# A change to a kernel

A Trainium2 kernel in raw Bass. Each change is traced through the code before it is run; then its result is given, and at the end why.

## The inputs

From the reference program:

~~~python
kernel_name = 'mk_xattn_ffn_d1_seqx_r2_bac3b0'
~~~

The reference program's inputs, by name, type and shape:

~~~text
x: float32 [8, 512, 512]
ctx_1024: float32 [8, 512, 512]
L0_xattn_W_proj: float32 [512, 512]
L0_xattn_b_proj: float32 [512]
L0_ffn_wf: float32 [512, 512]
L0_ffn_uf: float32 [512, 512]
L0_ffn_bf: float32 [512]
L0_ffn_wi: float32 [512, 512]
L0_ffn_ui: float32 [512, 512]
L0_ffn_bi: float32 [512]
L0_ffn_wc: float32 [512, 512]
L0_ffn_uc: float32 [512, 512]
L0_ffn_bc: float32 [512]
L0_ffn_wo: float32 [512, 512]
L0_ffn_uo: float32 [512, 512]
L0_ffn_bo: float32 [512]
L0_ffn_in_c: float32 [512]
~~~

## The kernel

This version passes the check below.

~~~python
from contextlib import ExitStack
import concourse.bass as bass
from concourse import mybir
F32 = mybir.dt.float32
F32R = mybir.dt.float32r
ALU = mybir.AluOpType
ACT = mybir.ActivationFunctionType
P = 128
HEAD = 32
HPG = P // HEAD
WINDOW = 64
KEYS = P + 2 * WINDOW
EPS = 1e-5
NEG = -3.0e38
DMA = 16
def bass_xattn_ffn(nc, x, ctx_rows, ctx_t, w_proj, b_proj, w_gates, u_gates, biases, w_out, u_out, b_out, in_c,
                   out, x1_dram, x2t_dram):
    B, T, D = x.shape
    TT = T // P
    G = D // P
    SCALE = float(HEAD) ** -0.5
    NG = 3
    UNITS = NG * G
    TILES = B * TT
    SLOTS = TILES * G
    ALL_UNITS = B * UNITS
    KSTEPS = 2 * G
    KEY0 = [min(max(P * t - WINDOW, 0), T - KEYS) for t in range(TT)]
    MASK0 = [WINDOW + KEY0[t] - (P * t - WINDOW) for t in range(TT)]
    MASKW = KEYS + 2 * WINDOW
    FIRST_CELL = G * TT + 3
    OWN_BANKS = FIRST_CELL + 1
    XR = 4
    PAIR = 2
    chunks = [(gt, u, k) for gt in range(NG) for u in range(2) for k in range(0, G, PAIR)]
    NCH = len(chunks)
    cell_order = [(u, k) for u in range(2) for k in range(G)]
    cell_order += [(u, G + k) for u in range(2) for k in range(G)]
    cell_order += [(u, k) for u in range(2, UNITS - 1) for k in range(KSTEPS)]
    cell_order += [(UNITS - 1, G + k) for k in range(G)] + [(UNITS - 1, k) for k in range(G)]
    state_read = max(j for j, (_, part) in enumerate(cell_order) if part >= G)
    first_of = {u: min(j for j, (v, _) in enumerate(cell_order) if v == u) for u in range(UNITS)}
    last_of = {u: max(j for j, (v, _) in enumerate(cell_order) if v == u) for u in range(UNITS)}
    products = [(b, j) for b in range(B) for j in range(len(cell_order))]
    PER_SLOT = len(cell_order) // (TT * G)
    steps = []
    cells_done = 0
    gates_due = []
    def cells(n):
        nonlocal cells_done
        for b, j in products[cells_done:cells_done + n]:
            u, _ = cell_order[j]
            steps.append(("cell", (b, j)))
            if j == last_of[u]:
                steps.append(("gate", UNITS * b + u))
                gates_due.append(("blend", UNITS * b + u))
                if u == UNITS - 1:
                    gates_due.append(("state", G * b + G - 1))
            if j == state_read:
                gates_due.extend(("state", G * b + m) for m in range(G - 1))
        cells_done += min(n, len(products) - cells_done)
    def gates():
        while gates_due:
            steps.append(gates_due.pop(0))
    def tile_steps(kind, i):
        if 0 <= i < TILES:
            steps.append((kind, i))
    steps += [("load_x", 0), ("load_k", 0), ("load_bias", 0), ("load_x", 1), ("load_v", 0), ("load_x", 2)]
    steps += [("load_k", 1), ("load_v", 1), ("load_consts", 0)]
    steps += [("ln1", 0), ("ln1b", 0), ("bias", 0), ("query", 0), ("ln1", 1)]
    steps += [("score", 0), ("score", 1), ("exp", 0), ("recip", 0)]
    n = 0
    while cells_done < len(products):
        i, s = n // G, n % G
        if n < NCH:
            steps.append(("load_w", n))
        if s == 0:
            tile_steps("mult", i - 1)
        if n < SLOTS:
            steps.append(("turn", n))
        if n > FIRST_CELL:
            cells(2)
        if n + 2 < SLOTS:
            steps.append(("score", n + 2))
        if n + 1 < SLOTS:
            steps.append(("exp", n + 1))
        if n < SLOTS:
            steps.append(("value", n))
        gates()
        if n + 1 < SLOTS:
            steps.append(("recip", n + 1))
        if s == 0:
            tile_steps("ln1b", i + 1)
            tile_steps("bias", i + 1)
            tile_steps("proj", i - 1)
            tile_steps("resid", i - 1)
            tile_steps("load_k", i + 2)
            tile_steps("load_v", i + 1) if i > 0 else None
        if s == 1:
            tile_steps("stat2", i - 1)
            tile_steps("query", i + 1)
            tile_steps("ln2b", i - 1)
        if s == 2:
            tile_steps("turn2", i - 1)
            tile_steps("load_x", i + 3)
            tile_steps("ln1", i + 2)
        if s == 3:
            tile_steps("spread", i)
        if 1 <= n <= NCH:
            steps.append(("split", n - 1))
        for phase in range(3):
            if phase * G < n <= phase * G + G:
                steps.append((("state_set", "state_high", "state_low")[phase], n - phase * G - 1))
        if n >= FIRST_CELL:
            cells(PER_SLOT - 2)
        n += 1
        if n == SLOTS + G:
            steps.append(("load_out", 0))
    gates()
    RING = 8
    items = [(B - 1, 0), (B - 2, 0)] + [("base", t) for t in range(TT)]
    items += [(B - 1, t) for t in range(1, TT)] + [(B - 2, t) for t in range(1, TT)]
    items += [(b, t) for b in range(B - 3, -1, -1) for t in range(TT)]
    emptied = [j for j, it in enumerate(items) if it[0] == "base"] + [j for j, it in enumerate(items) if it[0] != "base"]
    empty_at = {j: r for r, j in enumerate(emptied)}
    outs = [items[j] for j in emptied[TT:]]
    X1_RING = 4 + 2 * G
    H_RING = 6
    with ExitStack() as ctx:
        def sb(name, shape, dt):
            return ctx.enter_context(nc.sbuf_tensor(name, shape, dt))
        def pb(name):
            return ctx.enter_context(nc.psum_tensor(name, [P, 512], F32))
        def sem(name):
            return ctx.enter_context(nc.semaphore(name))
        gate_w = sb("gate_w", [P, NG, 2, 2, G, D], F32R)
        state = sb("state", [P, G, T], F32)
        with nc.sbuf_tensor("early_w", [P, 2 * G, D], F32) as early_w:
            raw_w = [early_w[:, k:k + PAIR, :] for k in range(0, 2 * G, PAIR)]
        RAW = len(raw_w)
        x2t_odd = sb("x2t_odd", [P, 2, G, T], F32R)
        x2t_even = sb("x2t_even", [P, 2, G, T], F32R)
        x2t = [x2t_even, x2t_odd]
        state_hi = sb("state_hi", [P, G, T], F32R)
        state_lo = sb("state_lo", [P, G, T], F32R)
        wp = sb("wp", [P, G, D], F32)
        xr = sb("xr", [P, XR, D], F32)
        xn = sb("xn", [P, D], F32)
        x2 = sb("x2", [P, D], F32)
        queries = sb("queries", [P, 2, G, P], F32)
        keys = sb("keys", [P, 2, G, KEYS], F32)
        values = sb("values", [P, 2, 2, D], F32)
        probs = sb("probs", [P, 2, HPG, KEYS], F32)
        probs_t = sb("probs_t", [P, 2 * HPG, P], F32)
        recip = sb("recip", [P, G, P], F32)
        attn = sb("attn", [P, G, P], F32)
        gate = sb("gate", [P, 2, T], F32)
        mask = sb("mask", [P, MASKW], F32)
        ident = sb("ident", [P, P], F32)
        bp_row = sb("bp_row", [P, D], F32)
        rowmin = sb("rowmin", [P, 2, HPG], F32)
        rowsum = sb("rowsum", [P, 2, G, HPG], F32)
        invsum = sb("invsum", [P, 2, G, HPG], F32)
        bias = sb("bias", [P, NG, G], F32)
        c0 = sb("c0", [P, G], F32)
        half = sb("half", [P, 1], F32)
        st1 = sb("st1", [P, 2, 6], F32)
        mv1 = sb("mv1", [P, 2, 2], F32)
        ve1 = sb("ve1", [P, 2], F32)
        rs1 = sb("rs1", [P, 2], F32)
        st2 = sb("st2", [P, 2, 6], F32)
        mv2 = sb("mv2", [P, 2, 2], F32)
        ve2 = sb("ve2", [P, 2], F32)
        rs2 = sb("rs2", [P, 2], F32)
        ps_a = [pb(f"ps_a{h}") for h in range(HPG)]
        ps_v = pb("ps_v")
        ps_m = pb("ps_m")
        ps_g = [pb("ps_g0"), pb("ps_g1")]
        x_in = [sem(f"x_in{r}") for r in range(XR)]
        k_in = [sem("k_in0"), sem("k_in1")]
        v_in = [sem("v_in0"), sem("v_in1")]
        w_in = [sem(f"w_in{c}") for c in range(NCH)]
        const_in = sem("const_in"); bp_in = sem("bp_in"); wp_in = sem("wp_in")
        x1_out = [sem(f"x1_out{r}") for r in range(XR)]
        x2t_out = [sem("x2t_out0"), sem("x2t_out1")]
        raw_in = sem("raw_in"); bo_in = sem("bo_in")
        x2t_in = {b: sem(f"x2t_in{b}") for b in range(B - 2)}
        x1_in = [sem(f"x1_in{r}") for r in range(X1_RING)]
        stored = [sem(f"stored{r}") for r in range(H_RING)]
        consts = sem("consts"); rstd1 = sem("rstd1"); rstd2 = sem("rstd2"); xr_ready = sem("xr_ready")
        w_lo = sem("w_lo"); summed = sem("summed")
        stat1 = sem("stat1"); aggr1 = sem("aggr1"); var1 = sem("var1"); ln1 = sem("ln1")
        masked = sem("masked"); inverted = sem("inverted"); inv = sem("inv"); turned_b = sem("turned_b")
        attn_t = sem("attn_t"); x1_done = sem("x1_done")
        stat2 = sem("stat2"); aggr2 = sem("aggr2"); var2 = sem("var2"); x2_done = sem("x2_done"); x2_lo = sem("x2_lo")
        in_gate = sem("in_gate"); kept = sem("kept"); cell = sem("cell"); c_lo = sem("c_lo")
        bias_half = sem("bias_half"); c_set = sem("c_set"); c_init = sem("c_init")
        out_lo = sem("out_lo"); emptied_ps = sem("emptied_ps"); last_summed = sem("last_summed")
        q_ready = sem("q_ready"); expd = sem("expd"); turned_a = sem("turned_a"); recip_out = sem("recip_out")
        x2_hi = sem("x2_hi"); w_hi = sem("w_hi"); gated = sem("gated"); c_hi = sem("c_hi")
        out_hi = sem("out_hi"); tanhed = sem("tanhed")
        q_turned = sem("q_turned"); scored = sem("scored"); turned = sem("turned"); valued = sem("valued")
        spread = sem("spread"); projected = sem("projected"); state_used = sem("state_used")
        x2_turned = sem("x2_turned"); gate_sum = sem("gate_sum")
        out_sum = sem("out_sum")
        raw_wo = keys[:, :, :, :].rearrange("p a g k -> p (a g k)").rearrange("p (k n) -> p k n", n=D)
        raw_uo = values[:, :, :, :].rearrange("p a c n -> p (a c) n")
        wo_hi, wo_lo = gate_w[:, 0, 0, 0], gate_w[:, 0, 0, 1]
        uo_hi, uo_lo = gate_w[:, 0, 1, 0], gate_w[:, 0, 1, 1]
        base = state
        probs_rows = probs[:, :, :, :].rearrange("p a h k -> p (a h k)").rearrange("p (r n) -> p r n", n=D)
        x1_ring = [probs_rows[:, r, :] for r in range(4)]
        x1_ring += [raw_wo[:, k, :] for k in range(G)] + [raw_uo[:, k, :] for k in range(G)]
        h_ring = [probs_t[:, HPG * r:HPG * (r + 1), :].rearrange("p a q -> p (a q)") for r in range(2)]
        h_ring += [xr[:, r, :] for r in range(XR)]
        x2t_home = {B - 1: x2t[(B - 1) % 2], B - 2: x2t[B % 2]}
        for r, b in enumerate(range(B - 3, 1, -1)):
            x2t_home[b] = gate_w[:, 1 + r // 2, r % 2]
        x2t_home[1] = x2t_home[B - 1]
        x2t_home[0] = x2t_home[B - 2]
        ps_turn = [ps_g if n < OWN_BANKS else ps_a for n in range(SLOTS)]
        ps_ring = ps_a + [ps_v, ps_m] + ps_g
        block = ctx.enter_context(nc.Block())
        def need(eng, s, n):
            if n > 0:
                eng.wait_ge(s, n)
        @block.sync
        def _(sp):
            x_rows = x.rearrange("b (t p) n -> (b t) p n", p=P)
            x1_rows = x1_dram.rearrange("b (t p) n -> (b t) p n", p=P)
            out_rows = out.rearrange("b (t p) n -> (b t) p n", p=P)
            k_cols = ctx_t.rearrange("b (g p) k -> b p g k", p=P)
            def load_x1(first, last):
                for o in range(first, last):
                    b, t = outs[o]
                    sp.dma_start(x1_ring[o % X1_RING], x1_rows[TT * b + t]).then_inc(x1_in[o % X1_RING], DMA)
            for kind, i in steps:
                b, t = (i // TT, i % TT) if isinstance(i, int) else (0, 0)
                if kind == "load_x":
                    need(sp, x1_out[i % XR], DMA * (i // XR))
                    need(sp, x2_done, i - XR + 1)
                    sp.dma_start(xr[:, i % XR, :], x_rows[i]).then_inc(x_in[i % XR], DMA)
                if kind == "load_bias":
                    sp.dma_start(bp_row[:, :], b_proj.partition_broadcast(P)).then_inc(bp_in, DMA)
                if kind == "load_consts":
                    sp.dma_start(c0[:, :], in_c).then_inc(const_in, DMA)
                    for gt in range(NG):
                        sp.dma_start(bias[:, gt, :], biases[gt]).then_inc(const_in, DMA)
                if kind == "load_k":
                    need(sp, scored, G * (i - 1))
                    sp.dma_start(keys[:, i % 2], k_cols[b, :, :, KEY0[t]:KEY0[t] + KEYS]).then_inc(k_in[i % 2], DMA)
                if kind == "load_v":
                    need(sp, valued, G * (i - 1))
                    rows = ctx_rows[b, KEY0[t]:KEY0[t] + KEYS, :].rearrange("(c p) n -> p c n", p=P)
                    sp.dma_start(values[:, i % 2], rows).then_inc(v_in[i % 2], DMA)
                    if i == 1:
                        sp.dma_start(wp[:, :, :], w_proj.rearrange("(k p) n -> p k n", p=P)).then_inc(wp_in, DMA)
                if kind == "load_w":
                    gt, u, k = chunks[i]
                    rows = (u_gates if u else w_gates)[gt][k * P:(k + PAIR) * P, :]
                    need(sp, w_lo, PAIR * (i - RAW + 1))
                    sp.dma_start(raw_w[i % RAW], rows.rearrange("(k p) n -> p k n", p=P)).then_inc(w_in[i], DMA)
                if kind == "ln2b":
                    sp.wait_ge(x1_done, i + 1)
                    sp.dma_start(x1_rows[i], xr[:, i % XR, :]).then_inc(x1_out[i % XR], DMA)
                if kind == "turn2" and b < B - 2:
                    sp.wait_ge(x2_lo, i + 1)
                    sp.dma_start(x2t_dram[b, :, :, :, t * P:(t + 1) * P],
                                 x2t[b % 2][:, :, :, t * P:(t + 1) * P].bitcast(F32)).then_inc(x2t_out[b % 2], DMA)
                if kind == "load_out":
                    sp.wait_ge(scored, SLOTS)
                    sp.wait_ge(valued, SLOTS)
                    sp.dma_start(raw_wo, w_out.rearrange("(k p) n -> p k n", p=P)).then_inc(raw_in, DMA)
                    sp.dma_start(raw_uo, u_out.rearrange("(k p) n -> p k n", p=P)).then_inc(raw_in, DMA)
                    sp.wait_ge(xr_ready, TILES)
                    sp.dma_start(bp_row[:, :], b_out.partition_broadcast(P)).then_inc(bo_in, DMA)
                    sp.wait_ge(turned, 2 * SLOTS)
                    for r in range(XR):
                        sp.wait_ge(x1_out[r], DMA * (TILES // XR))
                    load_x1(0, 4)
            def reload(b):
                for part in range(2):
                    sp.dma_start(x2t_home[b][:, part].bitcast(F32), x2t_dram[b, :, part]).then_inc(x2t_in[b], DMA)
            for r in range(2):
                sp.wait_ge(x2t_out[r], DMA * TT * (B // 2 - 1))
            sp.wait_ge(gate_sum, ALL_UNITS - 1)
            reload(B - 3)
            sp.wait_ge(out_lo, 2 * G)
            load_x1(4, 8)
            reload(B - 4)
            load_x1(8, X1_RING)
            sp.wait_ge(gate_sum, ALL_UNITS)
            reload(B - 5)
            reload(B - 6)
            for o, (b, t) in enumerate(outs):
                if o >= X1_RING:
                    sp.wait_ge(summed, o - X1_RING + 1)
                    load_x1(o, o + 1)
                if o >= 1:
                    b, t = outs[o - 1]
                    sp.wait_ge(summed, o)
                    sp.dma_start(out_rows[TT * b + t], h_ring[(o - 1) % H_RING]).then_inc(stored[(o - 1) % H_RING], DMA)
                if o == 2 * TT + 1:
                    sp.wait_ge(out_sum, 3 * TT)
                    reload(1)
                    reload(0)
            last = len(outs) - 1
            b, t = outs[last]
            sp.wait_ge(last_summed, 1)
            sp.dma_start(out_rows[TT * b + t], h_ring[last % H_RING]).then_inc(stored[last % H_RING], DMA)
            for r in range(H_RING):
                sp.wait_ge(stored[r], DMA * len(range(r, len(outs), H_RING)))
        @block.gpsimd
        def _(pool):
            pool.memset(ident[:, :], 0.0).then_inc(consts, 1)
            pool.memset(mask[:, :], 0.0).then_inc(consts, 1)
            pool.memset(half[:, :], -0.5).then_inc(consts, 1)
            pool.wait_ge(consts, 3)
            pool.affine_select(out=ident[:, :], in_=ident[:, :], compare_op=ALU.not_equal, fill=1.0,
                               base=0, pattern=[[-1, P]], channel_multiplier=1).then_inc(consts, 1)
            pool.affine_select(out=mask[:, :], in_=mask[:, :], compare_op=ALU.is_ge, fill=NEG,
                               base=-WINDOW, pattern=[[1, MASKW]], channel_multiplier=-1).then_inc(consts, 1)
            pool.wait_ge(consts, 5)
            pool.affine_select(out=mask[:, :], in_=mask[:, :], compare_op=ALU.is_ge, fill=NEG,
                               base=3 * WINDOW, pattern=[[-1, MASKW]], channel_multiplier=1).then_inc(consts, 1)
            for kind, i in steps:
                if kind == "ln1":
                    pool.wait_ge(var1, i + 1)
                    pool.tensor_tensor(rs1[:, i % 2:i % 2 + 1], ve1[:, i % 2:i % 2 + 1], half[:, :], ALU.pow)\
                        .then_inc(rstd1, 1)
                if kind == "bias":
                    pool.wait_ge(ln1, i + 1)
                    if i == 0:
                        pool.wait_ge(bp_in, DMA)
                    pool.tensor_tensor(xr[:, i % XR, :], xr[:, i % XR, :], bp_row[:, :], ALU.add).then_inc(xr_ready, 1)
                if kind == "split":
                    gt, u, k0 = chunks[i]
                    for k in range(k0, k0 + PAIR):
                        pool.wait_ge(w_hi, PAIR * i + k - k0 + 1)
                        pool.tensor_tensor(gate_w[:, gt, u, 1, k, :], raw_w[i % RAW][:, k - k0, :],
                                           gate_w[:, gt, u, 0, k, :].bitcast(F32), ALU.subtract).then_inc(w_lo, 1)
                if kind == "stat2":
                    pool.wait_ge(var2, i + 1)
                    pool.tensor_tensor(rs2[:, i % 2:i % 2 + 1], ve2[:, i % 2:i % 2 + 1], half[:, :], ALU.pow)\
                        .then_inc(rstd2, 1)
            for o in range(len(outs) - 1):
                pool.wait_ge(tanhed, o + 1)
                pool.wait_ge(x1_in[o % X1_RING], DMA * (o // X1_RING + 1))
                row = h_ring[o % H_RING]
                pool.tensor_tensor(row, row, x1_ring[o % X1_RING], ALU.add).then_inc(summed, 1)
        @block.tensor
        def _(pe):
            def product(ps, lhs, rhs, start, stop):
                pe.matmul(ps, lhs[0], rhs[0], start=start, stop=False)
                pe.matmul(ps, lhs[0], rhs[1], start=False, stop=False)
                return pe.matmul(ps, lhs[1], rhs[0], start=False, stop=stop)
            pe.wait_ge(consts, 4)
            for kind, i in steps:
                if kind == "query":
                    pe.wait_ge(ln1, i + 1)
                    need(pe, q_ready, i)
                    need(pe, x1_done, i - 1)
                    for g in range(G):
                        mm = pe.transpose(ps_m[:, g * P:(g + 1) * P], xn[:, g * P:(g + 1) * P], ident[:, :])
                    mm.then_inc(q_turned, 1)
                if kind == "score":
                    tile, g = i // G, i % G
                    if g == 0:
                        pe.wait_ge(k_in[tile % 2], DMA * (tile // 2 + 1))
                        pe.wait_ge(q_ready, tile + 1)
                    need(pe, masked, HPG * i)
                    if i - 2 >= OWN_BANKS:
                        pe.wait_ge(turned_a, i - 1)
                        pe.wait_ge(turned_b, i - 1)
                    for h in range(HPG):
                        rows = slice(HEAD * h, HEAD * (h + 1))
                        mm = pe.matmul(ps_a[h][:, 0:KEYS], queries[rows, tile % 2, g, :], keys[rows, tile % 2, g, :],
                                       start=True, stop=True)
                    mm.then_inc(scored, 1)
                if kind == "turn":
                    if i >= OWN_BANKS:
                        pe.wait_ge(masked, HPG * min(i + 2, SLOTS))
                    else:
                        need(pe, turned_a, i)
                        need(pe, turned_b, i)
                    for h in range(HPG):
                        pe.wait_ge(expd, HPG * i + h + 1)
                        for c in range(2):
                            at_ = ((h % 2) * 2 + c) * P
                            mm = pe.transpose(ps_turn[i][h // 2][:, at_:at_ + P], probs[:, i % 2, h, c * P:(c + 1) * P],
                                              ident[:, :])
                        if h % 2 == 1:
                            mm.then_inc(turned, 1)
                if kind == "value":
                    tile, g = i // G, i % G
                    pe.wait_ge(turned_a, i + 1)
                    pe.wait_ge(turned_b, i + 1)
                    if g == 0:
                        pe.wait_ge(v_in[tile % 2], DMA * (tile // 2 + 1))
                        need(pe, attn_t, tile)
                    for c in range(2):
                        for h in range(HPG):
                            mm = pe.matmul(ps_v[HEAD * h:HEAD * (h + 1), g * P:(g + 1) * P],
                                           values[:, tile % 2, c, g * P + HEAD * h:g * P + HEAD * (h + 1)],
                                           probs_t[:, 2 * h + c, :], start=(c == 0), stop=(c == 1))
                    mm.then_inc(valued, 1)
                if kind == "spread":
                    pe.wait_ge(inv, G * (i + 1))
                    need(pe, q_ready, min(i + 2, TILES))
                    need(pe, x2_lo, i)
                    for g in range(G):
                        mm = pe.transpose(ps_m[:, g * P:(g + 1) * P], recip[:, g, :], ident[:, :])
                    mm.then_inc(spread, 1)
                if kind == "proj":
                    if i == 0:
                        pe.wait_ge(wp_in, DMA)
                    pe.wait_ge(attn_t, i + 1)
                    for k in range(G):
                        mm = pe.matmul(ps_m[:, :], attn[:, k, :], wp[:, k, :], start=(k == 0), stop=(k == G - 1))
                    mm.then_inc(projected, 1)
                if kind == "turn2":
                    pe.wait_ge(x2_done, i + 1)
                    need(pe, q_ready, min(i + 3, TILES))
                    for k in range(G):
                        mm = pe.transpose(ps_m[:, k * P:(k + 1) * P], x2[:, k * P:(k + 1) * P], ident[:, :])
                    mm.then_inc(x2_turned, 1)
                if kind == "cell":
                    b, j = i
                    u, part = cell_order[j]
                    m, gt, k = u // NG, u % NG, part % G
                    if j == 0:
                        pe.wait_ge(w_lo, PAIR * NCH)
                        pe.wait_ge(turned_a, OWN_BANKS)
                        pe.wait_ge(turned_b, OWN_BANKS)
                        pe.wait_ge(x2_lo, TT * (b + 1))
                    if j == first_of[u]:
                        need(pe, gated, UNITS * b + u - 1)
                    if u == 0 and part >= G:
                        pe.wait_ge(c_lo, G * b + k + 1)
                    if part < G:
                        moving = (x2t[b % 2][:, 0, k, :], x2t[b % 2][:, 1, k, :])
                    else:
                        moving = (state_hi[:, k, :], state_lo[:, k, :])
                    w = gate_w[:, gt, part // G, :, k, m * P:(m + 1) * P]
                    mm = product(ps_g[u % 2][:, :], (w[:, 0, :], w[:, 1, :]), moving, j == first_of[u], j == last_of[u])
                    if j == last_of[u]:
                        mm.then_inc(gate_sum, 1)
                    if j == state_read:
                        mm.then_inc(state_used, 1)
            for j, (b, t) in enumerate(items):
                ps = ps_ring[j % RING]
                if j == 0:
                    pe.wait_ge(out_lo, G)
                if j == 2:
                    pe.wait_ge(out_lo, 2 * G)
                    pe.wait_ge(c_lo, G * (B + 1))
                if j == RING - 2:
                    pe.wait_ge(gated, ALL_UNITS)
                if j >= RING:
                    pe.wait_ge(emptied_ps, empty_at[j - RING] + 1)
                if b != "base" and b < B - 2:
                    pe.wait_ge(x2t_in[b], 2 * DMA)
                cols = slice(t * P, (t + 1) * P)
                for k in range(G):
                    if b == "base":
                        mm = product(ps[:, :], (state_hi[:, k, cols], state_lo[:, k, cols]),
                                     (uo_hi[:, k, :], uo_lo[:, k, :]), k == 0, k == G - 1)
                    else:
                        mm = product(ps[:, :], (x2t_home[b][:, 0, k, cols], x2t_home[b][:, 1, k, cols]),
                                     (wo_hi[:, k, :], wo_lo[:, k, :]), k == 0, k == G - 1)
                mm.then_inc(out_sum, 1)
        @block.scalar
        def _(act):
            for kind, i in steps:
                if kind == "query":
                    act.wait_ge(q_turned, i + 1)
                    need(act, scored, G * (i - 1))
                    act.activation(queries[:, i % 2], ps_m[:, :].rearrange("p (g q) -> p g q", g=G), ACT.Copy)\
                       .then_inc(q_ready, 1)
                if kind == "exp":
                    need(act, inverted, i - 2 * G + 1)
                    for h in range(HPG):
                        act.wait_ge(masked, HPG * i + h + 1)
                        row = probs[:, i % 2, h, :]
                        act.activation(row, row, ACT.Exp, bias=rowmin[:, i % 2, h:h + 1], scale=-1.0,
                                       accum_out=rowsum[:, i // G % 2, i % G, h:h + 1]).then_inc(expd, 1)
                if kind == "turn":
                    act.wait_ge(turned, 2 * i + 1)
                    need(act, valued, i)
                    act.activation(probs_t[:, 0:HPG, :], ps_turn[i][0][:, :].rearrange("p (a q) -> p a q", a=HPG), ACT.Copy)\
                       .then_inc(turned_a, 1)
                if kind == "spread":
                    act.wait_ge(spread, i + 1)
                    need(act, projected, i)
                    act.activation(attn[:, :, :], ps_m[:, :].rearrange("p (g q) -> p g q", g=G), ACT.Copy)\
                       .then_inc(recip_out, 1)
                if kind == "turn2":
                    b, t = i // TT, i % TT
                    act.wait_ge(x2_turned, i + 1)
                    if t == 0 and b >= 2:
                        act.wait_ge(gate_sum, UNITS * (b - 1))
                        act.wait_ge(x2t_out[b % 2], DMA * TT * (b // 2))
                    act.activation(x2t[b % 2][:, 0, :, t * P:(t + 1) * P], ps_m[:, :].rearrange("p (k q) -> p k q", k=G),
                                   ACT.Copy).then_inc(x2_hi, 1)
                if kind == "split":
                    gt, u, k0 = chunks[i]
                    act.wait_ge(w_in[i], DMA)
                    for k in range(k0, k0 + PAIR):
                        act.activation(gate_w[:, gt, u, 0, k, :], raw_w[i % RAW][:, k - k0, :], ACT.Copy)\
                           .then_inc(w_hi, 1)
                if kind == "state_high":
                    act.wait_ge(c_init, i + 1)
                    act.activation(state_hi[:, i, :], state[:, i, :], ACT.Copy, scale=0.5).then_inc(c_hi, 1)
                if kind == "gate":
                    b, m, gt = i // UNITS, i % UNITS // NG, i % NG
                    act.wait_ge(gate_sum, i + 1)
                    if i == 0:
                        act.wait_ge(bias_half, 1)
                    if gt == 2:
                        act.wait_ge(in_gate, G * b + m + 1)
                    else:
                        need(act, cell, G * b + m)
                    act.activation(gate[:, min(gt, 1), :], ps_g[i % 2][:, :], ACT.Tanh, bias=bias[:, gt, m:m + 1],
                                   scale=1.0 if gt == 0 else 0.5).then_inc(gated, 1)
                    if i == ALL_UNITS - 3:
                        act.wait_ge(raw_in, 2 * DMA)
                        for k in range(2 * G):
                            hi, raw = (wo_hi, raw_wo) if k < G else (uo_hi, raw_uo)
                            act.activation(hi[:, k % G, :], raw[:, k % G, :], ACT.Copy).then_inc(out_hi, 1)
                if kind == "state":
                    b, m = i // G, i % G
                    act.wait_ge(state_used, b + 1)
                    act.wait_ge(cell, i + 1)
                    act.activation(state_hi[:, m, :], state[:, m, :], ACT.Copy, scale=0.5).then_inc(c_hi, 1)
            for o in range(len(outs)):
                row = h_ring[o % H_RING]
                act.wait_ge(emptied_ps, TT + o + 1)
                act.activation(row, row, ACT.Tanh).then_inc(tanhed, 1)
        @block.vector
        def _(dve):
            for m in range(G):
                dve.memset(state[:, m, :], 0.0).then_inc(c_set, 1)
            dve.wait_ge(consts, 6)
            for kind, i in steps:
                if kind == "ln1":
                    r = i % 2
                    dve.wait_ge(x_in[i % XR], DMA * (i // XR + 1))
                    dve.bn_stats(st1[:, r, :], xr[:, i % XR, :]).then_inc(stat1, 1)
                    dve.wait_ge(stat1, i + 1)
                    dve.bn_aggr(mv1[:, r, :], st1[:, r, :]).then_inc(aggr1, 1)
                    dve.wait_ge(aggr1, i + 1)
                    need(dve, rstd1, i - 1)
                    dve.tensor_scalar(ve1[:, r:r + 1], mv1[:, r, 1:2], EPS, None, ALU.add).then_inc(var1, 1)
                if kind == "ln1b":
                    r = i % 2
                    dve.wait_ge(rstd1, i + 1)
                    need(dve, q_turned, i)
                    dve.tensor_scalar(xn[:, :], xr[:, i % XR, :], mv1[:, r, 0:1], rs1[:, r:r + 1],
                                      ALU.subtract, ALU.mult).then_inc(ln1, 1)
                if kind == "score":
                    t = i // G % TT
                    dve.wait_ge(scored, i + 1)
                    need(dve, expd, HPG * (i - 1))
                    for h in range(HPG):
                        dve.tensor_tensor_reduce(probs[:, i % 2, h, :], ps_a[h][:, 0:KEYS],
                                                 mask[:, MASK0[t]:MASK0[t] + KEYS], -SCALE, -NEG, ALU.add, ALU.min,
                                                 rowmin[:, i % 2, h:h + 1]).then_inc(masked, 1)
                if kind == "recip":
                    r, g = i // G % 2, i % G
                    dve.wait_ge(expd, HPG * (i + 1))
                    dve.reciprocal(invsum[:, r, g, :], rowsum[:, r, g, :]).then_inc(inverted, 1)
                    dve.wait_ge(inverted, i + 1)
                    need(dve, spread, i // G)
                    dve.tensor_copy(recip[:, g, :].rearrange("p (h d) -> p h d", h=HPG),
                                    invsum[:, r, g, :].unsqueeze(2).to_broadcast([P, HPG, HEAD])).then_inc(inv, 1)
                if kind == "turn":
                    dve.wait_ge(turned, 2 * i + 2)
                    need(dve, valued, i)
                    dve.tensor_copy(probs_t[:, HPG:2 * HPG, :], ps_turn[i][1][:, :].rearrange("p (a q) -> p a q", a=HPG))\
                       .then_inc(turned_b, 1)
                if kind == "mult":
                    dve.wait_ge(recip_out, i + 1)
                    dve.wait_ge(valued, G * (i + 1))
                    rows = attn[:, :, :].rearrange("p g q -> p (g q)")
                    dve.tensor_tensor(rows, ps_v[:, :], rows, ALU.mult).then_inc(attn_t, 1)
                if kind == "resid":
                    row = xr[:, i % XR, :]
                    dve.wait_ge(projected, i + 1)
                    dve.wait_ge(xr_ready, i + 1)
                    dve.tensor_tensor(row, ps_m[:, :], row, ALU.add).then_inc(x1_done, 1)
                if kind == "stat2":
                    r = i % 2
                    row = xr[:, i % XR, :]
                    dve.wait_ge(x1_done, i + 1)
                    dve.bn_stats(st2[:, r, :], row).then_inc(stat2, 1)
                    dve.wait_ge(stat2, i + 1)
                    dve.bn_aggr(mv2[:, r, :], st2[:, r, :]).then_inc(aggr2, 1)
                    dve.wait_ge(aggr2, i + 1)
                    need(dve, rstd2, i - 1)
                    dve.tensor_scalar(ve2[:, r:r + 1], mv2[:, r, 1:2], EPS, None, ALU.add).then_inc(var2, 1)
                if kind == "ln2b":
                    r = i % 2
                    dve.wait_ge(rstd2, i + 1)
                    need(dve, x2_turned, i)
                    dve.tensor_scalar(x2[:, :], xr[:, i % XR, :], mv2[:, r, 0:1], rs2[:, r:r + 1],
                                      ALU.subtract, ALU.mult).then_inc(x2_done, 1)
                if kind == "turn2":
                    b, t = i // TT, i % TT
                    cols = slice(t * P, (t + 1) * P)
                    dve.wait_ge(x2_hi, i + 1)
                    dve.tensor_tensor(x2t[b % 2][:, 1, :, cols], ps_m[:, :].rearrange("p (k q) -> p k q", k=G),
                                      x2t[b % 2][:, 0, :, cols].bitcast(F32), ALU.subtract).then_inc(x2_lo, 1)
                if kind == "state_set":
                    if i == 0:
                        dve.wait_ge(const_in, DMA * (NG + 1))
                        dve.tensor_scalar(bias[:, 1:NG, :], bias[:, 1:NG, :], 0.5, None, ALU.mult).then_inc(bias_half, 1)
                    dve.wait_ge(c_set, i + 1)
                    dve.tensor_scalar(state[:, i, :], state[:, i, :], c0[:, i:i + 1], 2.0, ALU.add, ALU.mult)\
                       .then_inc(c_init, 1)
                if kind == "state_low":
                    dve.wait_ge(c_hi, i + 1)
                    dve.scalar_tensor_tensor(out=state_lo[:, i, :], in0=state[:, i, :], scalar=0.5,
                                             in1=state_hi[:, i, :].bitcast(F32), op0=ALU.mult, op1=ALU.subtract)\
                       .then_inc(c_lo, 1)
                if kind == "blend":
                    b, m, gt = i // UNITS, i % UNITS // NG, i % NG
                    if gt == 1:
                        dve.wait_ge(gated, i + 1)
                        dve.scalar_tensor_tensor(out=gate[:, 0, :], in0=gate[:, 1, :], scalar=1.0, in1=gate[:, 0, :],
                                                 op0=ALU.add, op1=ALU.mult).then_inc(in_gate, 1)
                    if gt == 2:
                        dve.wait_ge(gated, i + 1)
                        dve.scalar_tensor_tensor(out=gate[:, 1, :], in0=gate[:, 1, :], scalar=1.0, in1=state[:, m, :],
                                                 op0=ALU.add, op1=ALU.mult).then_inc(kept, 1)
                        dve.wait_ge(kept, G * b + m + 1)
                        dve.scalar_tensor_tensor(out=state[:, m, :], in0=gate[:, 1, :], scalar=0.5, in1=gate[:, 0, :],
                                                 op0=ALU.mult, op1=ALU.add).then_inc(cell, 1)
                    if i == ALL_UNITS - 2:
                        for k in range(2 * G):
                            lo, hi, raw = (wo_lo, wo_hi, raw_wo) if k < G else (uo_lo, uo_hi, raw_uo)
                            dve.wait_ge(out_hi, k + 1)
                            dve.tensor_tensor(lo[:, k % G, :], raw[:, k % G, :], hi[:, k % G, :].bitcast(F32),
                                              ALU.subtract).then_inc(out_lo, 1)
                if kind == "state":
                    m = i % G
                    dve.wait_ge(c_hi, G + i + 1)
                    dve.scalar_tensor_tensor(out=state_lo[:, m, :], in0=state[:, m, :], scalar=0.5,
                                             in1=state_hi[:, m, :].bitcast(F32), op0=ALU.mult, op1=ALU.subtract)\
                       .then_inc(c_lo, 1)
            dve.wait_ge(bo_in, DMA)
            dve.wait_ge(c_lo, G * (B + 1))
            for r, j in enumerate(emptied):
                b, t = items[j]
                ps = ps_ring[j % RING]
                dve.wait_ge(out_sum, j + 1)
                if b == "base":
                    dve.tensor_tensor(base[:, t, :], ps[:, :], bp_row[:, :], ALU.add).then_inc(emptied_ps, 1)
                else:
                    o = r - TT
                    if o == 0:
                        dve.wait_ge(emptied_ps, TT)
                    need(dve, stored[o % H_RING], DMA * (o // H_RING))
                    dve.tensor_tensor(h_ring[o % H_RING], ps[:, :], base[:, t, :], ALU.add).then_inc(emptied_ps, 1)
            o = len(outs) - 1
            row = h_ring[o % H_RING]
            dve.wait_ge(tanhed, o + 1)
            dve.wait_ge(x1_in[o % X1_RING], DMA * (o // X1_RING + 1))
            dve.tensor_tensor(row, row, x1_ring[o % X1_RING], ALU.add).then_inc(last_summed, 1)
def kernel(x, ctx_1024, L0_xattn_W_proj, L0_xattn_b_proj, L0_ffn_wf, L0_ffn_uf, L0_ffn_bf, L0_ffn_wi,
           L0_ffn_ui, L0_ffn_bi, L0_ffn_wc, L0_ffn_uc, L0_ffn_bc, L0_ffn_wo, L0_ffn_uo, L0_ffn_bo, L0_ffn_in_c):
    import numpy as np
    import concourse.bacc as bacc
    from concourse.bass_utils import run_bass_kernel_spmd
    def transposed(a):
        return np.ascontiguousarray(np.swapaxes(np.asarray(a), -1, -2))
    def columns(a):
        return np.ascontiguousarray(np.asarray(a).reshape(-1, P).T)
    arrays = {
        "x": np.ascontiguousarray(x),
        "ctx_rows": np.ascontiguousarray(ctx_1024), "ctx_t": transposed(ctx_1024),
        "w_proj": transposed(L0_xattn_W_proj), "b_proj": np.ascontiguousarray(L0_xattn_b_proj),
        "w_c": transposed(L0_ffn_wc), "w_i": transposed(L0_ffn_wi), "w_f": transposed(L0_ffn_wf),
        "u_c": transposed(L0_ffn_uc), "u_i": transposed(L0_ffn_ui), "u_f": transposed(L0_ffn_uf),
        "b_c": columns(L0_ffn_bc), "b_i": columns(L0_ffn_bi), "b_f": columns(L0_ffn_bf),
        "w_out": transposed(L0_ffn_wo), "u_out": transposed(L0_ffn_uo), "b_out": np.ascontiguousarray(L0_ffn_bo),
        "in_c": columns(L0_ffn_in_c),
    }
    nc = bacc.Bacc("TRN2", target_bir_lowering=False, num_devices=1, dynamic_dma_scratch_size=1024)
    d = {n: nc.dram_tensor(n, a.shape, mybir.dt.from_np(a.dtype), kind="ExternalInput").ap()
         for n, a in arrays.items()}
    out = nc.dram_tensor("out", arrays["x"].shape, F32, kind="ExternalOutput").ap()
    x1_dram = nc.dram_tensor("x1_dram", arrays["x"].shape, F32, kind="Internal").ap()
    B, T, D = arrays["x"].shape
    x2t_dram = nc.dram_tensor("x2t_dram", (B, P, 2, D // P, T), F32, kind="Internal").ap()
    bass_xattn_ffn(nc, d["x"], d["ctx_rows"], d["ctx_t"], d["w_proj"], d["b_proj"],
                   [d["w_c"], d["w_i"], d["w_f"]], [d["u_c"], d["u_i"], d["u_f"]],
                   [d["b_c"], d["b_i"], d["b_f"]], d["w_out"], d["u_out"], d["b_out"], d["in_c"], out, x1_dram, x2t_dram)
    r = run_bass_kernel_spmd(nc, [arrays], core_ids=[0])
    return r.results[0]["out"]
~~~

## The check

Each version is built for the chip and then run in the instruction-level simulator with its race detector on. The run must end, and the outputs must be finite and agree with the reference within bounds. A version can fail by a data race, a semaphore race, a deadlock, NaN or inf, wrong values, a read of memory that it has not written, or a refusal by the build. The simulator fills memory that was never written with NaN and refuses most reads of bytes that still belong to an earlier tile. The race detector takes semaphore waits and drains, with what follows from them, as order. Queue order serves between TensorE's matmuls and transposes, except in the row-tile case below; on another engine it does not order a compute instruction's write after an earlier compute instruction's read, whatever the distance. It also counts as data races, when nothing orders them, two engines on one PSUM bank and 32-partition quadrant, reads included; two matmuls from different row tiles of one tiling mode into one bank and quadrant; and two Pool instructions in which different Q7 cores both read or both write the same 16 partitions, the cores being counted from each operand's start partition. A wait on an engine's compute instruction covers its earlier compute instructions. Most reads of SBUF or PSUM bytes last written under another tensor's name are refused, padding included.

## Change 1, to the kernel above

~~~diff
--- before.py
+++ after.py
@@ -25,7 +25,8 @@
     SLOTS = TILES * G
     ALL_UNITS = B * UNITS
     KSTEPS = 2 * G
-    KEY0 = [min(max(P * t - WINDOW, 0), T - KEYS) for t in range(TT)]
+    KEY0 = [max(P * t - WINDOW, 0) for t in range(TT)]
+    SEEN = [min(P * (t + 1) + WINDOW, T) - KEY0[t] for t in range(TT)]
     MASK0 = [WINDOW + KEY0[t] - (P * t - WINDOW) for t in range(TT)]
     MASKW = KEYS + 2 * WINDOW
     FIRST_CELL = G * TT + 3
@@ -43,6 +44,8 @@
     last_of = {u: max(j for j, (v, _) in enumerate(cell_order) if v == u) for u in range(UNITS)}
     products = [(b, j) for b in range(B) for j in range(len(cell_order))]
     PER_SLOT = len(cell_order) // (TT * G)
+    def v_loads(i):
+        return 1 if SEEN[i % TT] == KEYS else 2
     steps = []
     cells_done = 0
     gates_due = []
@@ -248,11 +251,16 @@
                         sp.dma_start(bias[:, gt, :], biases[gt]).then_inc(const_in, DMA)
                 if kind == "load_k":
                     need(sp, scored, G * (i - 1))
-                    sp.dma_start(keys[:, i % 2], k_cols[b, :, :, KEY0[t]:KEY0[t] + KEYS]).then_inc(k_in[i % 2], DMA)
+                    sp.dma_start(keys[:, i % 2, :, 0:SEEN[t]], k_cols[b, :, :, KEY0[t]:KEY0[t] + SEEN[t]])\
+                      .then_inc(k_in[i % 2], DMA)
                 if kind == "load_v":
                     need(sp, valued, G * (i - 1))
-                    rows = ctx_rows[b, KEY0[t]:KEY0[t] + KEYS, :].rearrange("(c p) n -> p c n", p=P)
-                    sp.dma_start(values[:, i % 2], rows).then_inc(v_in[i % 2], DMA)
+                    rows = ctx_rows[b, KEY0[t]:KEY0[t] + SEEN[t], :]
+                    if v_loads(i) == 1:
+                        sp.dma_start(values[:, i % 2], rows.rearrange("(c p) n -> p c n", p=P)).then_inc(v_in[i % 2], DMA)
+                    else:
+                        sp.dma_start(values[:, i % 2, 0], rows[0:P, :]).then_inc(v_in[i % 2], DMA)
+                        sp.dma_start(values[0:SEEN[t] - P, i % 2, 1], rows[P:SEEN[t], :]).then_inc(v_in[i % 2], DMA)
                     if i == 1:
                         sp.dma_start(wp[:, :, :], w_proj.rearrange("(k p) n -> p k n", p=P)).then_inc(wp_in, DMA)
                 if kind == "load_w":
@@ -372,9 +380,10 @@
                     if i - 2 >= OWN_BANKS:
                         pe.wait_ge(turned_a, i - 1)
                         pe.wait_ge(turned_b, i - 1)
+                    seen = SEEN[tile % TT]
                     for h in range(HPG):
                         rows = slice(HEAD * h, HEAD * (h + 1))
-                        mm = pe.matmul(ps_a[h][:, 0:KEYS], queries[rows, tile % 2, g, :], keys[rows, tile % 2, g, :],
+                        mm = pe.matmul(ps_a[h][:, 0:seen], queries[rows, tile % 2, g, :], keys[rows, tile % 2, g, 0:seen],
                                        start=True, stop=True)
                     mm.then_inc(scored, 1)
                 if kind == "turn":
@@ -387,8 +396,9 @@
                         pe.wait_ge(expd, HPG * i + h + 1)
                         for c in range(2):
                             at_ = ((h % 2) * 2 + c) * P
-                            mm = pe.transpose(ps_turn[i][h // 2][:, at_:at_ + P], probs[:, i % 2, h, c * P:(c + 1) * P],
-                                              ident[:, :])
+                            some = min(SEEN[i // G % TT] - c * P, P)
+                            mm = pe.transpose(ps_turn[i][h // 2][0:some, at_:at_ + P],
+                                              probs[:, i % 2, h, c * P:c * P + some], ident[:, :])
                         if h % 2 == 1:
                             mm.then_inc(turned, 1)
                 if kind == "value":
@@ -396,13 +406,14 @@
                     pe.wait_ge(turned_a, i + 1)
                     pe.wait_ge(turned_b, i + 1)
                     if g == 0:
-                        pe.wait_ge(v_in[tile % 2], DMA * (tile // 2 + 1))
+                        pe.wait_ge(v_in[tile % 2], DMA * sum(v_loads(j) for j in range(tile % 2, tile + 1, 2)))
                         need(pe, attn_t, tile)
                     for c in range(2):
+                        some = min(SEEN[tile % TT] - c * P, P)
                         for h in range(HPG):
                             mm = pe.matmul(ps_v[HEAD * h:HEAD * (h + 1), g * P:(g + 1) * P],
-                                           values[:, tile % 2, c, g * P + HEAD * h:g * P + HEAD * (h + 1)],
-                                           probs_t[:, 2 * h + c, :], start=(c == 0), stop=(c == 1))
+                                           values[0:some, tile % 2, c, g * P + HEAD * h:g * P + HEAD * (h + 1)],
+                                           probs_t[0:some, 2 * h + c, :], start=(c == 0), stop=(c == 1))
                     mm.then_inc(valued, 1)
                 if kind == "spread":
                     pe.wait_ge(inv, G * (i + 1))
@@ -481,7 +492,7 @@
                     need(act, inverted, i - 2 * G + 1)
                     for h in range(HPG):
                         act.wait_ge(masked, HPG * i + h + 1)
-                        row = probs[:, i % 2, h, :]
+                        row = probs[:, i % 2, h, 0:SEEN[i // G % TT]]
                         act.activation(row, row, ACT.Exp, bias=rowmin[:, i % 2, h:h + 1], scale=-1.0,
                                        accum_out=rowsum[:, i // G % 2, i % G, h:h + 1]).then_inc(expd, 1)
                 if kind == "turn":
@@ -562,8 +573,8 @@
                     dve.wait_ge(scored, i + 1)
                     need(dve, expd, HPG * (i - 1))
                     for h in range(HPG):
-                        dve.tensor_tensor_reduce(probs[:, i % 2, h, :], ps_a[h][:, 0:KEYS],
-                                                 mask[:, MASK0[t]:MASK0[t] + KEYS], -SCALE, -NEG, ALU.add, ALU.min,
+                        dve.tensor_tensor_reduce(probs[:, i % 2, h, 0:SEEN[t]], ps_a[h][:, 0:SEEN[t]],
+                                                 mask[:, MASK0[t]:MASK0[t] + SEEN[t]], -SCALE, -NEG, ALU.add, ALU.min,
                                                  rowmin[:, i % 2, h:h + 1]).then_inc(masked, 1)
                 if kind == "recip":
                     r, g = i // G % 2, i % G
~~~

### Trace

1. The hunks in order.
 - Header: `KEY0` loses its upper clamp, and `SEEN` and `v_loads` are new.
 - `load_k`: fills only `keys[:, i % 2, :, 0:SEEN[t]]`, on `k_in`.
 - `load_v`: one DMA for a full window, else two DMAs on `v_in[i % 2]`, the second into `values[0:SEEN[t] - P, i % 2, 1]`.
 - `score` on TensorE: narrows the columns of `ps_a[h]` and `keys`.
 - `turn` on TensorE: narrows the output partitions in `ps_turn[i][h // 2]` and the columns of `probs`.
 - `value`: a new `v_in` count, with contraction rows `0:some` of `values` and `probs_t`.
 - `exp` on ScalarE and `score` on VectorE: narrow the `probs`, `ps_a` and mask columns.
 - Not touched: the two `turn` copies on ScalarE and VectorE, and `recip`.

2. Sizes. The 512-column rearranges over `D` give D = 512 and G = 4. `gate_w[:, 1 + r // 2, r % 2]` for b from B-3 down to 2, with the reloads through B-6, fits B = 8. `ps_g` takes T columns in one bank, so T = 512 and TT = 4. Then TILES = 32, SLOTS = 128, KEYS = 256, FIRST_CELL = 19 and OWN_BANKS = 20.
 - `KEY0` = 0, 64, 192, 320.
 - `SEEN` = 192, 256, 256, 192.
 - `MASK0` = 128, 64, 64, 64.

3. Is the mask still aligned? The mask is zero for column c in [p+64, p+192].
 - At t = 0, c = 128 + key, so keys p-64 to p+64 are kept.
 - At t = 3, c = 64 + j and key = 320 + j, so j runs from p to p+128. For query 384+p that is keys 320+p to 448+p, the same window.
 - The highest mask column read is 128+192 = 320 or 64+256 = 320, inside MASKW = 384.
 
 Each row keeps at least one valid key, since the diagonal lies inside the window. The dropped keys were masked for every query of the tile, so the sums are unchanged.

4. Do the `v_in` counts match? `v_loads` is 2, 1, 1, 2 over t.
 - Tile 0: `sum` over j = 0 gives 2, a wait of 32, and two DMAs add 32.
 - Tile 1: a wait of 16, one DMA.
 - Tile 2: j = 0, 2 gives 3, a wait of 48, and 32 + 16 were posted.
 - Tile 3: j = 1, 3 gives 3, a wait of 48.
 - Tile 31: the odd tiles give 1+2 repeated eight times, 24 loads, a wait of 384.
 
 Could the second DMA's increments meet an earlier wait? `load_v` for tile i waits on `valued` at G*(i-1), and for i = 2 that is 4, which follows tile 0's `v_in` wait on TensorE. Only the two DMAs of one tile are in flight together, and their wait is for the full total, so no partial mix can satisfy it. `k_in` still takes one DMA per tile.

5. Are the bytes of `keys`, `values` and `probs` that are read also written?
 - `score` reads `keys[rows, tile % 2, g, 0:seen]`, exactly what `load_k` filled.
 - `value` at c = 1 reads `values[0:64, ...]`, which the second DMA filled (rows 128 to 191).
 - VectorE writes `probs[..., 0:192]`, Exp rewrites the same columns, and the transposes read 0:128 and 128:192.
 
 These agree. `raw_wo` and `raw_uo` are loaded whole before they are read, and `x1_ring` rows in `probs` are whole DMA destinations.

6. The transposes at slot 0. Here t = 0. For c = 0, `some = min(192, 128)` = 128. For c = 1, `some = min(192 - 128, 128)` = 64. So the output at c = 1 is `ps_turn[0][h // 2][0:64, at_:at_ + P]`, with `at_` = 128 for even h and 384 for odd h. Partitions 64 to 127 of columns 128:256 and 384:512 get nothing. The PSUM page says a matmul output touches the quadrants it writes; 64 is a whole number of quadrants, so no rounding reaches partitions 64 and up, and it would set bits, not data, in any case.

7. Who reads those bytes? The ScalarE copy is unchanged: `act.activation(probs_t[:, 0:HPG, :], ps_turn[i][0][:, :].rearrange(...), ACT.Copy)`. It covers all 128 partitions and 512 columns. The VectorE copy reads `ps_turn[i][1][:, :]` over the same extent.

8. Was the bank written earlier under the same name? `ps_turn` is `ps_g` for n < 20, so slot 0 uses `ps_g[0]` and `ps_g[1]`. The other writers of `ps_g` are `cell`, from n = 19 on, and the output products through `ps_ring`, after all steps. No memset touches `ps_g`; the Pool memsets are on `ident`, `mask` and `half`, and VectorE's is on `state`. The slot-0 transposes are therefore the first writes in those banks, and both copies then read a quarter of each bank that nothing has written. The order is forced: `act.wait_ge(turned, 2 * i + 1)` admits the copy straight after the first two heads' transposes.

9. Would the unwritten data be harmless downstream? `value` at t = 0, c = 1 uses `probs_t[0:64, ...]`, so partitions 64 and up never enter a product. The result itself would not be spoiled, and on silicon the stale data would be ignored. The copy instruction still reads unwritten PSUM, which the simulator fills with NaN, and the check names such a read as a failure. In slots 4 to 11 (t = 1 and 2) the transposes are full height, but slot 0 comes first.

10. The remaining places.
 - Contraction of 64 rows at partition 0 is a legal start, and all c = 1 products share that row start, so they are not two row tiles of one mode.
 - The accumulation keeps `start` at c = 0, on the same partitions and columns as c = 1.
 - The score matmuls keep one bank per head.
 - `ps_a` in slots 20 and up already holds finite data on all partitions, since scores wrote `[:, 0:192]` and `[:, 0:256]`. Whether columns 384:512 above partition 63 are filled depends on a full-height turn coming first; slot 20 is tile 5, t = 1, which is full height.
 - No wait was removed and no cycle is added.

11. Weighing. Masks, counts and narrowed operands hold together. The one fault is certain on every schedule: in slot 0 the full-height copies out of `ps_g` read partitions 64 to 127 of the c = 1 columns before anything wrote them. It could be reported as NaN on the way, but its nature is a read of never-written memory, since no arithmetic makes the NaN. The forecast is a failure of that kind at the first `turn` copy.

Verdict before the run: it reads memory that it has not written, or goes out of bounds (chance of passing: 5 in 100).

### Result

The version read memory that it had not written, or went out of bounds.

~~~text
RuntimeError: Attempt to read data for psum tensor ps_g0 (id: 7) accessed memory that's partially uninitialized
~~~

## Trying a fix

Trace step 8 found it: `ps_g0` (id: 7) is `ps_turn[0][0]`, so the refused read is ScalarE's copy in slot 0. VectorE's copy of `ps_turn[0][1]` makes the same slip. The fix tried here makes both copy only what the transposes wrote.

~~~diff
--- before.py
+++ after.py
@@ -47,4 +47,7 @@
     def v_loads(i):
         return 1 if SEEN[i % TT] == KEYS else 2
+    def turn_parts(i):
+        seen = SEEN[i // G % TT]
+        return [(P, 0, KEYS)] if seen == KEYS else [(P, 0, P), (seen - P, P, KEYS)]
     steps = []
     cells_done = 0
@@ -499,6 +502,9 @@
                     act.wait_ge(turned, 2 * i + 1)
                     need(act, valued, i)
-                    act.activation(probs_t[:, 0:HPG, :], ps_turn[i][0][:, :].rearrange("p (a q) -> p a q", a=HPG), ACT.Copy)\
-                       .then_inc(turned_a, 1)
+                    for some, lo, hi in turn_parts(i):
+                        dst = probs_t[0:some, 0:HPG, :].rearrange("p a q -> p (a q)").rearrange("p (h k) -> p h k", h=2)
+                        src = ps_turn[i][0][0:some, :].rearrange("p (h k) -> p h k", h=2)
+                        copied = act.activation(dst[:, :, lo:hi], src[:, :, lo:hi], ACT.Copy)
+                    copied.then_inc(turned_a, 1)
                 if kind == "spread":
                     act.wait_ge(spread, i + 1)
@@ -588,6 +594,9 @@
                     dve.wait_ge(turned, 2 * i + 2)
                     need(dve, valued, i)
-                    dve.tensor_copy(probs_t[:, HPG:2 * HPG, :], ps_turn[i][1][:, :].rearrange("p (a q) -> p a q", a=HPG))\
-                       .then_inc(turned_b, 1)
+                    for some, lo, hi in turn_parts(i):
+                        dst = probs_t[0:some, HPG:2 * HPG, :].rearrange("p a q -> p (a q)").rearrange("p (h k) -> p h k", h=2)
+                        src = ps_turn[i][1][0:some, :].rearrange("p (h k) -> p h k", h=2)
+                        copied = dve.tensor_copy(dst[:, :, lo:hi], src[:, :, lo:hi])
+                    copied.then_inc(turned_b, 1)
                 if kind == "mult":
                     dve.wait_ge(recip_out, i + 1)
~~~

Each copy now reads 128 partitions at c = 0 and 64 at c = 1 in edge tiles, exactly the transposes' output. `turned_a` and `turned_b` still rise once per slot, on the last copy, which covers the earlier one. The views keep the old block order. The remaining risks are the sliced views and a later fault the first one hid, such as the 64-row `value` products. A pass is likely. Chance of passing: 85 in 100.

The patched version passed the check.

The pass confirms that narrowing both copies closes the unwritten read, and the check reports no second fault behind it; the patched version was not run on a chip. This cures the fault: each copy takes only what the transposes of its slot wrote, and no wait is added. In edge tiles each engine gives up its single copy for two. The VectorE hunk was not tested alone.

## Why change 1 failed

The check counts most reads of memory that was never written as failures, such a copy's included, even when the bytes read are used by nothing; the rule is the check's own. Before the change, every transpose wrote all 128 partitions, so the full-height copies found each byte of their bank written.

By the code, a chip would be unharmed: `value` takes `probs_t[0:some, ...]`, so the copied garbage never enters a product. No chip run shows this.

The trace in hindsight. The trace reached the real cause, and steps 6 to 8 decided it. The result settles step 11's doubt between NaN and an unwritten read: the read itself was refused. Recounting the `v_in` totals and the unwritten quarter of each bank gives the same numbers. Step 3 is off by one: 320 is the end of the mask slice, which the slice leaves out, so the highest mask column read is 319, and its conclusion stands. Steps 3 to 5, on masks, counts and operands, agree with the pass of the patched version, which changes none of the lines they rest on. Step 10's question of which columns of `ps_a` a full-height turn had filled no longer matters there, since the copies stay within their own slot's transposes.

To carry over. When a producer's output is narrowed, check every instruction that still reads the old extent, and find who wrote the remaining bytes under that tensor's name before that read, even if the values read are never used.
